# A change to a kernel

A Trainium2 kernel in raw Bass. Each change is traced through the code before it is run; then its result is given, and at the end why.

## The inputs

From the reference program:

~~~python
kernel_name = 'mk_seq_postln_d2_jaxref_r4_4921a9'
~~~

The reference program's inputs, by name, type and shape:

~~~text
L0_attn_x: float32 [8, 512, 256]
L0_attn_conv_w: float32 [3, 256, 4]
L0_attn_conv_b: float32 [3, 256]
L0_attn_wr_w: float32 [3, 256, 256]
L0_attn_wr_b: float32 [3, 256]
L0_attn_wi_w: float32 [3, 256, 256]
L0_attn_wi_b: float32 [3, 256]
L0_attn_log_a: float32 [3, 256]
L0_attn_wo_w: float32 [3, 256, 256]
L0_attn_norm_w: float32 [3, 256]
L0_attn_norm_out_w: float32 [256]
L0_ffn_Wg: float32 [256, 8]
L0_ffn_W1: float32 [8, 256, 512]
L0_ffn_W2: float32 [8, 512, 256]
L1_attn_Wq: float32 [256, 256]
L1_attn_Wk: float32 [256, 256]
L1_attn_Wv: float32 [256, 256]
L1_attn_rel_table: float32 [511, 16]
L1_attn_gamma: float32 [256]
L1_attn_beta: float32 [256]
L1_ffn_router_w: float32 [256, 16]
L1_ffn_router_b: float32 [16]
L1_ffn_w1: float32 [16, 256, 512]
L1_ffn_b1: float32 [16, 512]
L1_ffn_w2: float32 [16, 512, 256]
L1_ffn_b2: float32 [16, 256]
~~~

## The kernel

This version passes the check below. Parts that the changes do not touch are left out, as marked.

~~~python
from contextlib import ExitStack
import numpy as np
import concourse.bass as bass
from concourse import mybir
F32 = mybir.dt.float32
F32R = mybir.dt.float32r
I32 = mybir.dt.int32
ALU = mybir.AluOpType
ACT = mybir.ActivationFunctionType
AX = mybir.AxisListType
P = 128
B, S, D = 8, 512, 256
T = B * S
TILES = T // P
DC = D // P
BANK = 512
LAYERS, TAPS = 3, 4
# ... lines 18 to 21 left out
COL_CONV, COL_CONV_B, COL_R_B, COL_I_B, COL_LOG_A, COL_NORM = 0, TAPS, TAPS + 1, TAPS + 2, TAPS + 3, TAPS + 4
COLS = TAPS + 5
class Stage:
    before = None
    def __init__(self, nc, ctx, tag):
        self.nc, self.ctx, self.tag, self.sems = nc, ctx, tag, []
        self.old, Stage.before = Stage.before, self
# ... lines 29 to 37 left out
    def sb(self, name, shape, dt=F32):
        return self.ctx.enter_context(self.nc.sbuf_tensor(f"{self.tag}_{name}", shape, dt))
    def ps(self, name, shape=(P, BANK), dt=F32):
        return self.ctx.enter_context(self.nc.psum_tensor(f"{self.tag}_{name}", list(shape), dt))
    def sem(self, name):
        sem = self.held.enter_context(self.nc.semaphore(f"{self.tag}_{name}"))
        self.sems.append(sem)
        return sem
# ... lines 46 to 49 left out
        self.eng, self.sem, self.n = eng, sem, 0
    def after(self, ins):
        self.n += 1
        ins.then_inc(self.sem, 1)
        self.eng.wait_ge(self.sem, self.n)
PAIRS = 4
# ... lines 56 to 59 left out
def recurrent_layers(nc, xT, gate_w, cols, h_out):
    with ExitStack() as ctx:
        st = Stage(nc, ctx, "rec")
        H = st.sb("H", [P, DC, B, PAD + S])
        W = st.sb("W", [P, LAYERS, 3, DC, D])
        CV = st.sb("CV", [P, LAYERS, DC, COLS])
        LNA = st.sb("LNA", [P, LAYERS, DC, 4])
# ... lines 67 to 71 left out
        R = st.sb("R", shape)
        I = st.sb("I", shape)
# ... lines 74 to 84 left out
        s_x = [st.sem(f"x_loaded{g}") for g in range(PAIRS)]
        s_w = [st.sem(f"weights_loaded{l}") for l in range(LAYERS)]
# ... lines 87 to 107 left out
        s_dve = st.sem("dve_chain")
# ... lines 109 to 114 left out
        def _(sp):
            for g in range(PAIRS):
                for c in range(DC):
                    sp.dma_start(H[:, c, GB * g:GB * (g + 1), PAD:], xv[:, c, GB * g:GB * (g + 1)]).then_inc(s_x[g], 16)
                if g == 0:
                    sp.dma_start(CV[:].rearrange("p l c k -> p (l c k)"), cols).then_inc(s_cv, 16)
                if g < LAYERS:
                    for m in range(3):
                        sp.dma_start(W[:, g, m], gate_w[g, m].rearrange("(c p) o -> p c o", p=P)).then_inc(s_w[g], 16)
# ... lines 124 to 137 left out
        def _(act):
            own = Chain(act, s_act)
            def conv_start(u):
                l, g = where(u)
                if l == 0:
                    act.wait_ge(s_x[g], 16 * DC)
# ... lines 144 to 148 left out
                for c in range(DC):
                    nc.scalar.activation(XC[u % XCS][:, c], H[:, c, GB * g:GB * (g + 1), PAD:], ACT.Identity,
                                         scale=CV[:, l, c, TAPS - 1:TAPS],
                                         bias=CV[:, l, c, COL_CONV_B:COL_CONV_B + 1]).then_inc(s_conv0, 1)
            def gate(u, m, dst, col):
                l, g = where(u)
                n = 2 * DC * GB * u + DC * GB * m
                for o in range(DC):
                    for b in range(GB):
                        n += 1
                        act.wait_ge(s_gate_mm, n)
                        nc.scalar.activation(dst[:, o, b], gate_ps[(n - 1) % 2][:], ACT.Sigmoid,
                                             bias=CV[:, l, o, col:col + 1]).then_inc(s_gate, 1)
# ... lines 162 to 170 left out
            def squares_of_decay(u):
# ... lines 172 to 175 left out
                for c in range(DC):
                    nc.scalar.activation(A2[u % 2][:, c], R[:, c], ACT.Exp,
                                         scale=LNA[:, l, c, 2:3]).then_inc(s_a2, 1)
# ... lines 179 to 181 left out
            def root(u):
                act.wait_ge(s_v, u + 1)
                own.after(nc.scalar.activation(A2[u % 2][:], A2[u % 2][:], ACT.Ln, scale=-1.0))
                nc.scalar.activation(A2[u % 2][:], A2[u % 2][:], ACT.Exp, scale=0.5).then_inc(s_root, 1)
# ... lines 186 to 193 left out
            def rms(u):
                for b in range(GB):
# ... lines 196 to 200 left out
                    nc.scalar.activation(RS[n % 2][:], RS[n % 2][:], ACT.Exp, scale=-0.5).then_inc(s_rs, 1)
# ... lines 202 to 233 left out
        def _(pe):
            pe.wait_ge(s_const, 5)
            def gate_products(u, first, last):
                l, g = where(u)
                if first == 0:
                    if g == 0:
                        pe.wait_ge(s_w[l], 16 * 3)
# ... lines 241 to 281 left out
        def _(dve):
            own = Chain(dve, s_dve)
            def conv(u):
                l, g = where(u)
                dve.wait_ge(s_conv0, DC * (u + 1))
                for tap in range(TAPS - 1):
                    if tap:
                        dve.wait_ge(s_dve, own.n)
                    for c in range(DC):
# ... lines 291 to 293 left out
                        if tap < TAPS - 2:
                            own.n += 1
                            ins.then_inc(s_dve, 1)
                        else:
                            ins.then_inc(s_conv, 1)
            def decay(u):
                l, g = where(u)
                dve.wait_ge(s_gate, 2 * DC * GB * u + DC * GB)
                for c in range(DC):
                    ins = nc.vector.tensor_scalar(LA[:, c], R[:, c], LNA[:, l, c, 1:2], LOG_MIN_DECAY, ALU.mult, ALU.max)
                    own.n += 1
                    ins.then_inc(s_dve, 1)
                dve.wait_ge(s_dve, own.n)
# ... lines 307 to 311 left out
                nc.vector.tensor_tensor(RT[u % 2][:], M[:, :, :, 1:], M[:, :, :, 0:S], ALU.subtract).then_inc(s_d, 1)
                dve.wait_ge(s_gate, 2 * DC * GB * (u + 1))
                dve.wait_ge(s_conv, DC * (u + 1))
                nc.vector.tensor_tensor(IX[u % 2][:], I[:], XC[u % XCS][:], ALU.mult).then_inc(s_ix, 1)
            def decay_square(u):
                dve.wait_ge(s_a2, DC * (u + 1))
                nc.vector.tensor_scalar(A2[u % 2][:], A2[u % 2][:], 1.0, -1e-6, ALU.subtract, ALU.min).then_inc(s_v, 1)
            def state(u):
# ... lines 320 to 325 left out
                for c in range(DC):
                    for b in range(GB):
                        scan = nc.vector.tensor_tensor_scan(HS[u % 2][:, c, b], RT[u % 2][:, c, b], IX[u % 2][:, c, b],
                                                            0.0, ALU.mult, ALU.add)
                scan.then_inc(s_h, 1)
            def normalise(u):
                l, g = where(u)
                for b in range(GB):
                    n = GB * u + b
                    dve.wait_ge(s_rs, n + 1)
                    for o in range(DC):
                        nc.vector.scalar_tensor_tensor(out=H[:, o, GB * g + b, PAD:], in0=y_ps[b][o][:],
                                                       scalar=CV[:, l, o, COL_NORM:COL_NORM + 1], in1=RS[n % 2][:],
                                                       op0=ALU.mult, op1=ALU.mult).then_inc(s_norm, 1)
# ... lines 340 to 345 left out
            for step in range(UNITS + 1):
                if step < UNITS:
                    decay_square(step)
                if step + 2 < UNITS:
                    conv(step + 2)
                if step < UNITS:
                    state(step)
                if step >= 1:
                    normalise(step - 1)
                if step + 1 < UNITS:
# ... lines 356 to 364 stand in the diff
        X = [st.sb(f"X{k}", [P, QT, D]) for k in range(N)]
        Y = [st.sb(f"Y{k}", [P, QT, D]) for k in range(N)]
# ... lines 367 to 384 stand in the diff
            z_ps = [st.ps(f"z{k}") for k in range(DC)]
        if router is not None:
            E = router.shape[1]
            WG = st.sb("WG", [P, DC, E])
            L_ps = st.ps("L")
# ... lines 390 to 399 stand in the diff
        s_mv1 = st.sem("y_moments")
        s_rstd1 = st.sem("y_rstd")
        s_mv = st.sem("moments")
        s_rstd = st.sem("rstd_ready")
        s_z = st.sem("z_ready")
        s_zt = st.sem("z_transposed")
        s_zc = st.sem("z_transpose_copied")
        s_lg = st.sem("logits_product")
        s_st = [st.sem(f"z_stored{k}") for k in range(N)]
# ... lines 409 to 415 stand in the diff
        def channels(a, q):
            return a.rearrange("(c p) t -> p c t", p=P)[:, :, QT * P * q:QT * P * (q + 1)]
        @block.sync
        def _(sp):
            def load(q):
                if rms_w is not None:
                    if q >= 2:
# ... lines 423 to 445 stand in the diff
                load(q)
# ... lines 447 to 459 stand in the diff
        @block.gpsimd
# ... lines 461 to 478 stand in the diff
                pe.wait_ge(s_yt_in[q % 2], 16 * (q // 2 + 1))
                for pair in range(QT // 2):
                    n = QT // 2 * q + pair
                    if n >= QT:
                        pe.wait_ge(s_y, 2 * (n - QT + 1))
                    for t in range(2):
                        j = 2 * pair + t
                        for c in range(DC):
                            at = t * D + c * P
                            mm = nc.tensor.transpose(y_ps[n % QT][:, at:at + P], YT[q % 2][:, c, j * P:(j + 1) * P], ident[:])
                    mm.then_inc(s_yt, 1)
            def z_transposes(q):
                pe.wait_ge(s_z, QT * (q + 1))
                for c in range(DC):
                    if q >= 1:
                        pe.wait_ge(s_zc, DC * (q - 1) + c + 1)
                    for j in range(QT):
                        mm = nc.tensor.transpose(z_ps[c][:, j * P:(j + 1) * P], Y[q % N][:, j, c * P:(c + 1) * P], ident[:])
# ... lines 497 to 505 left out
            if router is not None:
                pe.wait_ge(s_w, 16 * weights)
            for step in range(GROUPS + T_LAG + 1):
                if rms_w is not None and step < GROUPS:
                    y_transposes(step)
                if transposed and 0 <= step - T_LAG < GROUPS:
                    z_transposes(step - T_LAG)
                if router is not None and step - T_LAG >= 1:
                    logit_products(step - T_LAG - 1)
        @block.scalar
        def _(act):
            own = Chain(act, s_act)
            act.preload_act_table_set("natural_log_exp_and_others")
            act.wait_ge(s_eps, 3)
            def inverse_root(dst, src, bias, scale, done):
                own.after(nc.scalar.activation(dst, src, ACT.Ln, bias=bias, scale=scale))
                nc.scalar.activation(dst, dst, ACT.Exp, scale=-0.5).then_inc(done, 1)
            def first(q):
                k = q % N
                if q >= N and (rms_w is not None or affine is not None):
                    act.wait_ge(s_sum, q - N + 1)
                if rms_w is not None:
                    for j in range(QT):
                        n = QT // 2 * q + j // 2
                        act.wait_ge(s_yt, n + 1)
                        own.after(nc.scalar.activation(junk[:], y_ps[n % QT][:, (j % 2) * D:(j % 2 + 1) * D], ACT.Square,
                                                       accum_out=rstd1[:, k, j]))
                    inverse_root(rstd1[:, k], rstd1[:, k], eps[:, 1:2], 1.0 / D, s_rstd1)
# ... lines 534 to 544 stand in the diff
                if router is not None and q >= 2:
                    act.wait_ge(s_lg, q - 1)
# ... lines 547 to 559 stand in the diff
            def moments(src, stat, out, q, done):
                for j in range(QT):
                    own.n += 1
                    nc.vector.bn_stats(stat[:, q % N, j], src[:, j]).then_inc(s_dve, 1)
                dve.wait_ge(s_dve, own.n)
                for j in range(QT):
                    own.n += 1
                    ins = nc.vector.bn_aggr(out[:, q % N, j], stat[:, q % N, j])
                    if j < QT - 1:
                        ins.then_inc(s_dve, 1)
                own.n -= 1
                dve.wait_ge(s_dve, own.n)
                ins.then_inc(done, 1)
            def y_moments(q):
                dve.wait_ge(s_x[q % N], loads * (q // N + 1))
# ... lines 575 to 585 stand in the diff
                    dve.wait_ge(s_rstd1, q + 1)
                    if q >= N:
                        dve.wait_ge(s_st[k], 16 * (q // N))
                        if transposed:
                            dve.wait_ge(s_zt, DC * (q - N + 1))
# ... lines 591 to 627 stand in the diff
def identity(nc, ident, s_zero):
    with nc.Block() as block:
        @block.gpsimd
        def _(pool):
            nc.gpsimd.memset(ident[:], 0.0).then_inc(s_zero, 1)
            pool.wait_ge(s_zero, 1)
            nc.gpsimd.affine_select(out=ident[:], in_=ident[:], compare_op=ALU.not_equal, fill=1.0, base=0,
                                    pattern=[[-1, P]], channel_multiplier=1)
# ... lines 636 to 640 left out
def constants(nc, C, s):
    with nc.Block() as block:
        @block.gpsimd
        def _(pool):
            nc.gpsimd.iota(C["iota"][:], [[1, C["iota"].shape[1]]], base=0, channel_multiplier=0,
                           allow_small_or_imprecise_dtypes=True)
            nc.gpsimd.iota(C["token"][:], [[P, TILES]], base=1, channel_multiplier=1, allow_small_or_imprecise_dtypes=True)
            nc.gpsimd.memset(C["ones"][:], 1.0).then_inc(s, 1)
            nc.gpsimd.memset(C["below"][:], 1.0).then_inc(s, 1)
            pool.wait_ge(s, 2)
            nc.gpsimd.affine_select(out=C["below"][:], in_=C["below"][:], compare_op=ALU.is_gt, fill=0.0, base=0,
                                    pattern=[[1, P]], channel_multiplier=-1)
BITS = 30
def route(nc, tag, E, K, C, logits, bias, comb_out, TOK, TE, background=(), zeroed=()):
    NT = slot_tiles(E, K)
    CAP = T // E
    with ExitStack() as ctx:
        st = Stage(nc, ctx, tag)
        big = [P, E, TILES]
# ... lines 660 to 668 left out
        LB = st.sb("LB", [P, TILES, E])
        CB = st.sb("CB", [P, TILES, E])
# ... lines 671 to 712 left out
        s_comb = st.sem("weights_ready")
# ... lines 714 to 717 left out
        s_st = st.sem("weights_stored")
        s_dve = st.sem("dve_chain")
        block = ctx.enter_context(nc.Block())
        TURNS = TILES * K // SLOTS_AT_ONCE
        flat = lambda t: t[:].rearrange("p e j -> p (e j)")
        over_j = lambda t: t.unsqueeze(2).to_broadcast(big)
        over_e = lambda t: t.unsqueeze(1).to_broadcast(big)
        @block.sync
        def _(sp):
            if bias is not None:
                sp.dma_start(BI[:], bias.partition_broadcast(P)).then_inc(s_b, 16)
            if zeroed:
                sp.wait_ge(s_zeros, 1)
# ... lines 731 to 739 stand in the diff
        def _(pool):
            if zeroed:
                nc.gpsimd.memset(zeros[:], 0.0).then_inc(s_zeros, 1)
            nc.gpsimd.memset(KEEP[:], 1.0).then_inc(s_set, 1)
            nc.gpsimd.iota(WE[:, :, 0], [[-1, E]], base=E, channel_multiplier=0, allow_small_or_imprecise_dtypes=True).then_inc(s_set, 1)
            nc.gpsimd.memset(onesE[:], 1.0).then_inc(s_set, 1)
            pool.wait_ge(s_set, 1)
            nc.gpsimd.memset(KEEP[:, :, 0:1], 0.0).then_inc(s_set, 1)
            for dst, src, loaded in background:
                pool.dma_start(dst, src).then_inc(loaded, 16)
            st.clear_old(pool)
        @block.scalar
# ... lines 752 to 757 stand in the diff
            def count(rhs, n):
                step[0] += 1
                pe.wait_ge(s_mask, step[0])
                nc.tensor.matmul(cnt_ps[:, 0:n], C["ones"][:], rhs, start=True, stop=True).then_inc(s_count, 1)
            def ranks(mask):
                step[0] += 1
                pe.wait_ge(s_mask, step[0])
                nc.tensor.matmul(rank_ps[:, 0:E * TILES], C["below"][:], flat(mask), start=True, stop=True)
                nc.tensor.matmul(tot_ps[:, 0:E * TILES], C["ones"][:], flat(mask), start=True, stop=True).then_inc(s_count, 1)
            if K == 1:
                with pe.Fori(0, BITS // 2) as i:
                    pe.wait_ge(s_mask, i + 1)
                    nc.tensor.matmul(cnt_ps[:, 0:3 * E], C["ones"][:], cnt3[:].rearrange("p c e -> p (c e)"),
# ... lines 771 to 775 left out
            def fill(g, half, first=False, last=False):
                pe.wait_ge(s_oh, g + 1)
                for r in range(SLOTS_AT_ONCE):
                    pe.wait_ge(s_loh, g * SLOTS_AT_ONCE + (r + 1))
                    nc.tensor.matmul(tok_ps[:, 0:NT], LOH[half][:, r], HOH[half][:, r],
                                     start=first and r == 0, stop=last and r == SLOTS_AT_ONCE - 1).then_inc(s_free, 1)
            for g in range(2):
                fill(g, g, first=g == 0)
# ... lines 784 to 789 left out
        def _(dve):
            own = Chain(dve, s_dve)
            v = nc.vector
            step = [0]
            def after(ins):
                own.after(ins)
# ... lines 796 to 810 left out
            if bias is not None:
                dve.wait_ge(s_b, 16)
                after(v.tensor_tensor(LB[:], logits[:], BI[:].unsqueeze(1).to_broadcast([P, TILES, E]), ALU.add))
                src = LB
            else:
                src = logits
            after(v.tensor_reduce(m1[:], src[:], AX.X, ALU.max))
            v.tensor_tensor(LB[:], src[:], m1[:].unsqueeze(2).to_broadcast([P, TILES, E]), ALU.subtract).then_inc(s_sub, 1)
# ... lines 819 to 822 left out
            if K == 1:
# ... lines 824 to 826 left out
                with dve.Fori(0, BITS // 2) as i:
                    n0 = own.n
                    v.tensor_tensor(cand[:], thr[:].unsqueeze(1).to_broadcast([P, 3, E]), bits[:], ALU.bitwise_or).then_inc(s_dve, 1)
                    dve.wait_ge(s_dve, i * 7 + (n0 + 1))
                    v.tensor_tensor(A3[:], PR[:].unsqueeze(1).to_broadcast([P, 3, E, TILES]),
                                    cand[:].bitcast(F32).unsqueeze(3).to_broadcast([P, 3, E, TILES]), ALU.is_ge).then_inc(s_dve, 1)
                    dve.wait_ge(s_dve, i * 7 + (n0 + 2))
                    v.tensor_reduce(cnt3[:], A3[:], AX.X, ALU.add).then_inc(s_mask, 1)
                    dve.wait_ge(s_count, i + 1)
                    v.tensor_scalar(need3[:].rearrange("p c e -> p (c e)"), cnt_ps[:, 0:3 * E], float(CAP), None, ALU.is_ge).then_inc(s_dve, 1)
                    dve.wait_ge(s_dve, i * 7 + (n0 + 3))
                    v.tensor_reduce(need[:], need3[:].rearrange("p c e -> p e c"), AX.X, ALU.add).then_inc(s_dve, 1)
                    dve.wait_ge(s_dve, i * 7 + (n0 + 4))
                    v.tensor_tensor(pick[:], need[:], bits[:, 0], ALU.mult).then_inc(s_dve, 1)
                    dve.wait_ge(s_dve, i * 7 + (n0 + 5))
                    v.tensor_tensor(thr[:], thr[:], pick[:], ALU.bitwise_or).then_inc(s_dve, 1)
                    v.tensor_scalar(bits[:], bits[:], 2, None, ALU.logical_shift_right).then_inc(s_dve, 1)
                    dve.wait_ge(s_dve, i * 7 + (n0 + 7))
# ... lines 845 to 861 left out
                v.tensor_tensor(CB[:].rearrange("p j e -> p e j"), OH[0][:], PR[:], ALU.mult).then_inc(s_comb, 1)
            else:
# ... lines 864 to 874 left out
                v.tensor_tensor(CB[:], CB[:], m2[:].unsqueeze(2).to_broadcast([P, TILES, E]), ALU.mult).then_inc(s_comb, 1)
# ... lines 876 to 895 left out
            def one_hots(g, half):
# ... lines 897 to 902 left out
                for r in range(SLOTS_AT_ONCE):
                    k, j = (0, bass.ds(g * SLOTS_AT_ONCE + r, 1)) if K == 1 else (r, bass.ds(g, 1))
                    v.tensor_scalar(LOH[half][:, r], C["iota"][:, 0:P], LO[:, k, j], C["token"][:, j],
                                    ALU.is_equal, ALU.mult).then_inc(s_loh, 1)
# ... lines 907 to 920 left out
def experts(nc, tag, E, K, xe, TOK, TE, W1, W2, w_loaded, ident, outs, biases=None):
    NT = slot_tiles(E, K)
    R = 2 * SLOTS_AT_ONCE
    with ExitStack() as ctx:
        st = Stage(nc, ctx, tag)
# ... lines 926 to 929 left out
        Y = [st.sb(f"Y{r}", [P, D]) for r in range(R)]
# ... lines 931 to 949 left out
        s_y = st.sem("rows_ready")
# ... lines 951 to 953 left out
        def _(sp):
            if biases is not None:
                sp.dma_start(B1[:], biases[0].rearrange("e f -> (e f)").partition_broadcast(P)).then_inc(s_bias, 16)
                sp.dma_start(B2[:], biases[1].rearrange("e f -> (e f)").partition_broadcast(P)).then_inc(s_bias, 16)
        @block.gpsimd
        def _(pool):
# ... lines 960 to 963 left out
            def gather(n):
                if n >= R:
                    pool.wait_ge(s_y, n - R + 1)
# ... lines 967 to 970 left out
            def scatter(n):
                if K > 1 and n >= 2:
                    pool.wait_ge(s_sc[(n - 2) % R], 16 * ((n - 2) // R + 1))
                pool.wait_ge(s_y, n + 1)
                settle()
                nc.gpsimd.indirect_dma_start(out=outs[n % len(outs)], out_offset=bass.IndirectOffsetOnAxis(ap=TOK[:, n:n + 1], axis=0),
                                             in_=Y[n % R][:], in_offset=None, bounds_check=last_token, oob_is_err=False,
                                             compute_op=ALU.add if K > 1 else ALU.bypass).then_inc(s_sc[n % R], 16)
# ... lines 979 to 991 left out
        def _(pe):
# ... lines 993 to 1013 left out
            def rows(n, r, e):
                pe.wait_ge(s_ht, n + 1)
                wait(pe, s_y, n - 1)
# ... lines 1017 to 1043 left out
        def _(act):
# ... lines 1045 to 1057 left out
            def gate(n, r, g):
                e = act.value_load(TE[0:1, bass.ds(n, 1)], min_val=0, max_val=E - 1)
                if biases is None:
                    act.wait_ge(s_y_mm, n + 1)
                    wait(act, s_sc[r], g * 16)
                    src = y_ps[r % 2]
                else:
                    act.wait_ge(s_yb, n + 1)
                    src = Y[r]
                nc.scalar.activation(Y[r][:], src[:], ACT.Copy, scale=XG[r][:, bass.ds(e + D, 1)]).then_inc(s_y, 1)
# ... lines 1068 to 1083 left out
        def _(dve):
            def hidden_bias(n, r):
# ... lines 1086 to 1090 left out
                nc.vector.tensor_tensor(HB[r % 2][:], h_ps[r % 2][:], B1[:, bass.ds(e * F, F)], ALU.add).then_inc(s_hb, 1)
# ... lines 1092 to 1095 left out
            def out_bias(n, r, g):
# ... lines 1097 to 1101 left out
                nc.vector.tensor_tensor(Y[r][:], y_ps[r % 2][:], B2[:, bass.ds(e * D, D)], ALU.add).then_inc(s_yb, 1)
# ... lines 1103 to 1124 left out
def projections(nc, xT, wq, wk, wv, qk, V):
    with ExitStack() as ctx:
        st = Stage(nc, ctx, "prj")
        W = st.sb("W", [P, 3, DC, D])
        X = [st.sb(f"X{k}", [P, DC, S]) for k in range(2)]
# ... lines 1130 to 1133 left out
        s_w = st.sem("weights_loaded")
        s_x = [st.sem(f"x_loaded{k}") for k in range(2)]
# ... lines 1136 to 1140 left out
        s_st = [st.sem(f"qk_stored{k}") for k in range(2)]
# ... lines 1142 to 1144 left out
        def _(sp):
            for m, w in enumerate((wq, wk, wv)):
                sp.dma_start(W[:, m], w.rearrange("(c p) o -> p c o", p=P)).then_inc(s_w, 16)
            def store(b):
                for part, (tile, ready) in enumerate(((HI, s_hi), (LO, s_lo))):
                    sp.wait_ge(ready, NP * (b + 1))
                    for m in range(2):
                        dst = qk[m, part].rearrange("(c p) t -> p c t", p=P)[:, :, b * S:(b + 1) * S]
                        sp.dma_start(dst, tile[b % 2][:, m].bitcast(F32)).then_inc(s_st[b % 2], 16)
            for b in range(B):
# ... lines 1155 to 1157 left out
                sp.dma_start(X[b % 2][:], xT.rearrange("(c p) t -> p c t", p=P)[:, :, b * S:(b + 1) * S]).then_inc(s_x[b % 2], 16)
# ... lines 1159 to 1161 left out
            for k in range(2):
                sp.wait_ge(s_st[k], 64 * B // 2)
# ... lines 1164 to 1168 left out
        def _(pe):
            pe.wait_ge(s_w, 48)
            for b in range(B):
                pe.wait_ge(s_x[b % 2], 16 * (b // 2 + 1))
# ... lines 1173 to 1192 left out
        def _(act):
            for b in range(B):
                if b >= 2:
                    act.wait_ge(s_st[b % 2], 64 * (b // 2))
# ... lines 1197 to 1205 left out
        def _(dve):
            for b in range(B):
                if b >= 2:
                    dve.wait_ge(s_st[b % 2], 64 * (b // 2))
                for n in range(NP):
                    dve.wait_ge(s_hi, NP * b + n + 1)
                    nc.vector.tensor_tensor(LO[b % 2][:, n // DC, n % DC], qk_ps[n][:],
                                            HI[b % 2][:, n // DC, n % DC].bitcast(F32), ALU.subtract).then_inc(s_lo, 1)
def relative_part(nc, rel, V, ident, out, background=()):
    with ExitStack() as ctx:
        st = Stage(nc, ctx, "rel")
# ... lines 1217 to 1219 left out
        OUT = st.sb("OUT", [P, TILES, D])
# ... lines 1221 to 1228 left out
        s_st = st.sem("stored")
        block = ctx.enter_context(nc.Block())
        @block.sync
        def _(sp):
            sp.dma_start(G[:], rel).then_inc(s_g, 16)
            for half in range(2):
                sp.wait_ge(s_c, H // 2 * (half + 1))
                at = slice(half * D // 2, (half + 1) * D // 2)
                sp.dma_start(out.rearrange("(j p) d -> p j d", p=P)[:, :, at], OUT[:, :, at]).then_inc(s_st, 16)
            sp.wait_ge(s_st, 32)
        @block.gpsimd
        def _(pool):
            for dst, src, loaded in background:
                pool.dma_start(dst, src).then_inc(loaded, 16)
            st.clear_old(pool)
        @block.tensor
        def _(pe):
            pe.wait_ge(s_g, 16)
            for h in range(H + 1):
                if h < H:
                    if h >= 2:
                        pe.wait_ge(s_o, h - 1)
                    for kc in range(KC):
                        a0, b0 = 8 * (KC - 1 - kc), H - 1 - h
                        if h == 0:
# ... lines 1254 to 1257 left out
                if h >= 1:
# ... lines 1259 to 1262 left out
                    for qc in range(KC):
                        mm = nc.tensor.transpose(t_ps[g % 2][:, qc * P:(qc + 1) * P], O[g % 2][:, qc * P:(qc + 1) * P], ident[:])
# ... lines 1265 to 1287 left out
def attention(nc, qk, V, ident, rel_out, out):
    with ExitStack() as ctx:
        st = Stage(nc, ctx, "att")
        Q = [st.sb(f"Q{k}", [P, 2, S], F32R) for k in range(STACKS)]
        K = [st.sb(f"K{k}", [P, 2, S], F32R) for k in range(STACKS)]
# ... lines 1293 to 1321 left out
        s_dve = st.sem("dve_chain")
        s_st = [st.dge_sem(f"stored{k}") for k in range(2)]
# ... lines 1324 to 1342 left out
        def tokens(a, b):
            return a.rearrange("(j p) d -> p j d", p=P)[:, KC * b:KC * (b + 1), :]
        @block.sync
        def _(sp):
            for n in range(NGROUPS):
# ... lines 1348 to 1351 left out
                if g == 2:
                    if b >= 2:
                        sp.wait_ge(s_st[b % 2], 16 * (b // 2))
                    sp.dma_start(OUT[b % 2][:], tokens(rel_out, b)).then_inc(s_rel[b % 2], 16)
        @block.gpsimd
        def _(pool):
# ... lines 1358 to 1367 left out
            def add(n):
                b, g = where(n)
                pool.wait_ge(s_tmp, n + 1)
                if g == 0:
                    pool.wait_ge(s_rel[b % 2], 16 * (b // 2 + 1))
                o = OUT[b % 2][:, :, g * HG * DH:(g + 1) * HG * DH]
                nc.gpsimd.tensor_tensor(o, o, TMP[n % 2][:].rearrange("p k h d -> p k (h d)"), ALU.add).then_inc(s_o, 1)
                if g == PER - 1:
                    pool.wait_ge(s_o, n + 1)
                    pool.dma_start(tokens(out, b), OUT[b % 2][:]).then_inc(s_st[b % 2], 16)
# ... lines 1378 to 1383 left out
            for k in range(2):
                pool.wait_ge(s_st[k], 16 * B // 2)
# ... lines 1386 to 1473 left out
        def _(act):
# ... lines 1475 to 1485 left out
            for i in range(TWO):
# ... lines 1487 to 1489 left out
                for kc in range(KC):
                    for half in range(2):
                        act.wait_ge(s_stm, 2 * (i * KC + kc) + half + 1)
                        nc.scalar.activation(PT[n % 2][:, 2 * half + p, kc], st_ps[half][:], ACT.Exp, scale=SCALE).then_inc(s_p, 1)
# ... lines 1494 to 1500 left out
        def _(dve):
            own = Chain(dve, s_dve)
            def maximum(i, qc):
# ... lines 1504 to 1508 left out
                nc.vector.tensor_reduce(MX[n % 2][:, qc, :, p], s_ps[m % 2][:], AX.X, ALU.max).then_inc(s_mx, 1)
            def split(n):
# ... lines 1511 to 1514 left out
                nc.vector.tensor_tensor(MS[n % 2][:, :, :, 1], MX[n % 2][:], MS[n % 2][:, :, :, 0].bitcast(F32),
                                        ALU.subtract).then_inc(s_ms, 1)
            def scale(n):
# ... lines 1518 to 1522 left out
                nc.vector.tensor_tensor(TMP[n % 2][:], x[:, :, :, 0:DH], RC[n % 2][:].to_broadcast([P, KC, HG, DH]),
                                        ALU.mult).then_inc(s_tmp, 1)
# ... lines 1525 to 1546 left out
def expert_loads(W1, W2, w1, w2, E, loaded):
    loads = []
    for e in range(E):
        if W1 is not None:
            loads.append((W1[:, e * W_EXPERT:(e + 1) * W_EXPERT].rearrange("p (c f) -> p c f", c=DC),
                          w1[e].rearrange("(c p) f -> p c f", p=P), loaded))
        if W2 is not None:
            loads.append((W2[:, e * W_EXPERT:(e + 1) * W_EXPERT].rearrange("p (c f) -> p c f", c=FC),
                          w2[e].rearrange("(c p) f -> p c f", p=P), loaded))
    return loads
def two_layers(nc, xT, x, gate_w, cols, norm_out_w, wg0, w1_0, w2_0, wq, wk, wv, rel, gamma, beta,
               router_w, router_b, w1_1, b1, w2_1, b2, out):
    E0, E1, K1 = w1_0.shape[0], w1_1.shape[0], 4
    def dram(name, shape):
        return nc.dram_tensor(name, shape, F32).ap()
    hT = dram("recurrent_T", (D, T))
    x1 = dram("x1", (T, D + E0))
    moe0 = dram("moe0", (T, D))
    x2 = dram("x2", (T, D))
    x2T = dram("x2_T", (D, T))
    qk = dram("qk_pairs", (2, 2, D, T))
    att_rel = dram("attention_bias_part", (T, D))
    att = dram("attention", (T, D))
    x3 = dram("x3", (T, D + E1))
    moe1 = [dram(f"moe1_{k}", (T, D)) for k in range(2)]
    Stage.before = None
    whole = ExitStack()
    s_ident, s_patterns, s_w0, s_w1 = (whole.enter_context(nc.semaphore(name)) for name in (
        "ident_zeroed", "patterns_set", "experts0_loaded", "experts1_loaded"))
    with ExitStack() as ctx:
        def sb(c, name, shape, dt=F32):
            return c.enter_context(nc.sbuf_tensor(name, shape, dt))
        NT0, NT1 = slot_tiles(E0, 1), slot_tiles(E1, K1)
        ident = sb(ctx, "ident", [P, P])
        C = {"iota": sb(ctx, "iota", [P, max(NT0, NT1)]), "token": sb(ctx, "token", [P, TILES]),
             "ones": sb(ctx, "ones", [P, P]), "below": sb(ctx, "below", [P, P])}
        TOK = sb(ctx, "TOK", [P, NT1], I32)
        TE = sb(ctx, "TE", [1, NT1], I32)
        identity(nc, ident, s_ident)
        constants(nc, C, s_patterns)
        recurrent_layers(nc, xT, gate_w, cols, hT)
# ... lines 1588 to 1612 stand in the diff
    import concourse.bacc as _bacc
    from concourse import mybir as _mybir
    from concourse.bass_utils import run_bass_kernel_spmd as _run
    a = {k: _np.asarray(v) for k, v in inputs.items()}
    def channels(name):
        return a[name].reshape(LAYERS, DC, P, -1).transpose(2, 0, 1, 3)
    x = a["L0_attn_x"].reshape(T, D)
    gate_w = _np.stack([a["L0_attn_wr_w"], a["L0_attn_wi_w"], a["L0_attn_wo_w"]], 1).transpose(0, 1, 3, 2)
# ... lines 1621 to 1627 left out
    arrays = {
        "xT": x.T, "x": x, "gate_w": gate_w, "cols": cols.reshape(P, -1), "norm_out_w": a["L0_attn_norm_out_w"],
        "wg0": a["L0_ffn_Wg"], "w1_0": a["L0_ffn_W1"], "w2_0": a["L0_ffn_W2"],
        "wq": a["L1_attn_Wq"], "wk": a["L1_attn_Wk"], "wv": a["L1_attn_Wv"], "rel": rel,
        "gamma": a["L1_attn_gamma"], "beta": a["L1_attn_beta"],
        "router_w": a["L1_ffn_router_w"], "router_b": a["L1_ffn_router_b"],
        "w1_1": a["L1_ffn_w1"], "b1": a["L1_ffn_b1"], "w2_1": a["L1_ffn_w2"], "b2": a["L1_ffn_b2"],
# ... lines 1635 to 1645 left out
~~~

## The check

Each version is built for the chip and then run in the instruction-level simulator with its race detector on. The run must end, and the outputs must be finite and agree with the reference within bounds. A version can fail by a data race, a semaphore race, a deadlock, NaN or inf, wrong values, a read of memory that it has not written, or a refusal by the build. The simulator fills memory that was never written with NaN and refuses most reads of bytes that still belong to an earlier tile.

## Change 1, to the kernel above

~~~diff
--- before.py
+++ after.py
@@ -356,9 +356,10 @@
                     decay(step + 1)
 QT = 4
 GROUPS = TILES // QT
-T_LAG = 3
-def join(nc, tag, x, ys, out, ident, *, yT=None, rms_w=None, affine=None, outT=None, router=None, logits=None, bufs=GROUPS,
-         background=()):
+T_LAG = 2
+AHEAD = 2
+def join(nc, tag, x, ys, outs, ident, *, yT=None, rms_w=None, affine=None, plus=None, outT=None, router=None, logits=None,
+         bufs=GROUPS):
     N = bufs
     with ExitStack() as ctx:
         st = Stage(nc, ctx, tag)
@@ -367,18 +368,19 @@
         stats = st.sb("stats", [P, N, QT, 6])
         mv = st.sb("mv", [P, N, QT, 2])
         rstd = st.sb("rstd", [P, N, QT, 1])
+        shift = st.sb("shift", [P, N, QT, 1])
         eps = st.sb("eps", [P, 3])
         if rms_w is not None or affine is not None:
             stats1 = st.sb("stats1", [P, N, QT, 6])
             mv1 = st.sb("mv1", [P, N, QT, 2])
             rstd1 = st.sb("rstd1", [P, N, QT, 1])
-            WB = st.sb("WB", [P, 2, D])
+            shift1 = st.sb("shift1", [P, N, QT, 1])
+        if rms_w is not None or affine is not None or plus is not None:
+            WB = st.sb("WB", [P, D])
         if rms_w is not None:
             YT = [st.sb(f"YT{k}", [P, DC, QT * P]) for k in range(2)]
             junk = st.sb("junk", [P, D])
             y_ps = [st.ps(f"y{k}") for k in range(QT)]
-        if ys is not None and len(ys) > 1:
-            Y2 = [st.sb(f"Y2{k}", [P, QT, D]) for k in range(N)]
         transposed = outT is not None or router is not None
         if transposed:
             ZT = [st.sb(f"ZT{k}", [P, DC, QT * P]) for k in range(2)]
@@ -390,10 +392,12 @@
         s_x = [st.sem(f"x_loaded{k}") for k in range(N)]
         s_yt_in = [st.sem(f"yT_loaded{k}") for k in range(2)]
         s_w = st.sem("weights_loaded")
-        weights = (rms_w is not None) + 2 * (affine is not None) + (router is not None)
+        weights = (rms_w is not None) + (affine is not None) + (plus is not None) + (router is not None)
         s_eps = st.sem("eps_ready")
-        s_y2 = st.sem("ys_added")
-        s_xb = st.sem("beta_added")
+        s_shift1 = st.sem("y_shift")
+        s_yn = st.sem("y_normalised")
+        s_shift = st.sem("shift_ready")
+        s_plus = st.sem("next_residual_ready")
         s_yt = st.sem("y_transposed")
         s_y = st.sem("y_ready")
         s_sum = st.sem("sum_ready")
@@ -409,7 +413,7 @@
         s_tt = [st.sem(f"zT_stored{k}") for k in range(2)]
         s_act = st.sem("act_chain")
         s_dve = st.sem("dve_chain")
-        loads = 16 * (1 + (len(ys) if ys is not None else 0))
+        loads = 16 * (1 + (ys is not None))
         block = ctx.enter_context(nc.Block())
         def tokens(a, q):
             return a.rearrange("(j p) d -> p j d", p=P)[:, QT * q:QT * (q + 1), :]
@@ -423,23 +427,23 @@
                         sp.wait_ge(s_yt, QT // 2 * (q - 1))
                     sp.dma_start(YT[q % 2][:], channels(yT, q)).then_inc(s_yt_in[q % 2], 16)
                 if q >= N:
-                    sp.wait_ge(s_st[q % N], 16 * (q // N))
+                    sp.wait_ge(s_st[q % N], 16 * len(outs) * (q // N))
                     if transposed:
                         sp.wait_ge(s_zt, DC * (q - N + 1))
                 sp.dma_start(X[q % N][:], tokens(x, q)).then_inc(s_x[q % N], 16)
                 if ys is not None:
-                    for dst, y in zip((Y, Y2)[0:len(ys)] if len(ys) > 1 else (Y,), ys):
-                        sp.dma_start(dst[q % N][:], tokens(y, q)).then_inc(s_x[q % N], 16)
+                    sp.dma_start(Y[q % N][:], tokens(ys, q)).then_inc(s_x[q % N], 16)
             def store_T(q):
                 if outT is not None:
                     sp.wait_ge(s_zc, DC * (q + 1))
                     sp.dma_start(channels(outT, q), ZT[q % 2][:]).then_inc(s_tt[q % 2], 16)
             load(0)
             if rms_w is not None:
-                sp.dma_start(WB[:, 0], rms_w.partition_broadcast(P)).then_inc(s_w, 16)
+                sp.dma_start(WB[:], rms_w.partition_broadcast(P)).then_inc(s_w, 16)
             if affine is not None:
-                sp.dma_start(WB[:, 0], affine[1].partition_broadcast(P)).then_inc(s_w, 16)
-                sp.dma_start(WB[:, 1], affine[2].partition_broadcast(P)).then_inc(s_w, 16)
+                sp.dma_start(WB[:], affine[1].partition_broadcast(P)).then_inc(s_w, 16)
+            if plus is not None:
+                sp.dma_start(WB[:], plus.partition_broadcast(P)).then_inc(s_w, 16)
             if router is not None:
                 sp.dma_start(WG[:], router.rearrange("(c p) e -> p c e", p=P)).then_inc(s_w, 16)
             for q in range(1, N - 1):
@@ -447,13 +451,18 @@
             for q in range(GROUPS):
                 if q + N - 1 < GROUPS:
                     load(q + N - 1)
-                sp.wait_ge(s_z, QT * (q + 1))
-                sp.dma_start(tokens(out, q), Y[q % N][:]).then_inc(s_st[q % N], 16)
+                if plus is not None:
+                    sp.wait_ge(s_plus, q + 1)
+                    sp.dma_start(tokens(outs[0], q), X[q % N][:]).then_inc(s_st[q % N], 16)
+                else:
+                    sp.wait_ge(s_z, QT * (q + 1))
+                    for out in outs:
+                        sp.dma_start(tokens(out, q), Y[q % N][:]).then_inc(s_st[q % N], 16)
                 if q >= 1:
                     store_T(q - 1)
             store_T(GROUPS - 1)
             for k in range(N):
-                sp.wait_ge(s_st[k], 16 * GROUPS // N)
+                sp.wait_ge(s_st[k], 16 * len(outs) * GROUPS // N)
             if outT is not None:
                 for k in range(2):
                     sp.wait_ge(s_tt[k], 16 * GROUPS // 2)
@@ -461,18 +470,7 @@
         def _(pool):
             for k, value in enumerate((LN_EPS, RMS_EPS, affine[0] if affine is not None else LN_EPS)):
                 nc.gpsimd.memset(eps[:, k:k + 1], value).then_inc(s_eps, 1)
-            for dst, src, loaded in background:
-                pool.dma_start(dst, src).then_inc(loaded, 16)
             st.clear_old(pool)
-            if affine is not None:
-                pool.wait_ge(s_w, 16 * weights)
-                for q in range(GROUPS):
-                    pool.wait_ge(s_x[q % N], loads * (q // N + 1))
-                    nc.gpsimd.tensor_tensor(X[q % N][:], X[q % N][:], WB[:, 1:2].to_broadcast([P, QT, D]), ALU.add).then_inc(s_xb, 1)
-            if ys is not None and len(ys) > 1:
-                for q in range(GROUPS):
-                    pool.wait_ge(s_x[q % N], loads * (q // N + 1))
-                    nc.gpsimd.tensor_tensor(Y[q % N][:], Y[q % N][:], Y2[q % N][:], ALU.add).then_inc(s_y2, 1)
         @block.tensor
         def _(pe):
             def y_transposes(q):
@@ -534,11 +532,23 @@
                 if affine is not None:
                     act.wait_ge(s_mv1, q + 1)
                     inverse_root(rstd1[:, k], mv1[:, k, :, 1:2], eps[:, 2:3], 1.0, s_rstd1)
+            def y_normalise(q):
+                k = q % N
+                act.wait_ge(s_shift1, q + 1)
+                for j in range(QT):
+                    nc.scalar.activation(Y[k][:, j], Y[k][:, j], ACT.Identity, scale=rstd1[:, k, j],
+                                         bias=shift1[:, k, j]).then_inc(s_yn, 1)
             def second(q):
                 act.wait_ge(s_mv, q + 1)
                 if q >= N:
                     act.wait_ge(s_z, QT * (q - N + 1))
                 inverse_root(rstd[:, q % N], mv[:, q % N, :, 1:2], eps[:, 0:1], 1.0, s_rstd)
+            def normalise(q):
+                k = q % N
+                act.wait_ge(s_shift, q + 1)
+                for j in range(QT):
+                    nc.scalar.activation(Y[k][:, j], Y[k][:, j], ACT.Identity, scale=rstd[:, k, j],
+                                         bias=shift[:, k, j]).then_inc(s_z, 1)
             def copies(q):
                 if outT is not None and q >= 2:
                     act.wait_ge(s_tt[q % 2], 16 * (q // 2))
@@ -547,13 +557,20 @@
                 for c in range(DC):
                     act.wait_ge(s_zt, DC * q + c + 1)
                     nc.scalar.copy(ZT[q % 2][:, c], z_ps[c][:, 0:QT * P]).then_inc(s_zc, 1)
-            for step in range(GROUPS + T_LAG):
-                if step < GROUPS:
-                    first(step)
-                if 0 <= step - 1 < GROUPS:
-                    second(step - 1)
-                if transposed and step >= T_LAG:
-                    copies(step - T_LAG)
+            for t in range(-AHEAD, GROUPS + T_LAG):
+                if affine is not None:
+                    if 0 <= t + 2 < GROUPS:
+                        first(t + 2)
+                    if 0 <= t + 1 < GROUPS:
+                        y_normalise(t + 1)
+                elif rms_w is not None and 0 <= t + 1 < GROUPS:
+                    first(t + 1)
+                if 0 <= t < GROUPS:
+                    second(t)
+                if 0 <= t - 1 < GROUPS:
+                    normalise(t - 1)
+                if transposed and t >= T_LAG:
+                    copies(t - T_LAG)
         @block.vector
         def _(dve):
             own = Chain(dve, s_dve)
@@ -575,11 +592,11 @@
                 if q >= N:
                     dve.wait_ge(s_rstd1, q - N + 1)
                 moments(Y[q % N], stats1, mv1, q, s_mv1)
+            def minus(out, mean, scale):
+                return nc.vector.scalar_tensor_tensor(out=out, in0=mean, scalar=-1.0, in1=scale, op0=ALU.mult, op1=ALU.mult)
             def add(q):
                 k = q % N
                 dve.wait_ge(s_x[k], loads * (q // N + 1))
-                if ys is not None and len(ys) > 1:
-                    dve.wait_ge(s_y2, q + 1)
                 if q >= N:
                     dve.wait_ge(s_rstd, q - N + 1)
                 if rms_w is not None:
@@ -591,37 +608,41 @@
                     for j in range(QT):
                         n = QT // 2 * q + j // 2
                         nc.vector.scalar_tensor_tensor(out=Y[k][:, j], in0=y_ps[n % QT][:, (j % 2) * D:(j % 2 + 1) * D],
-                                                       scalar=rstd1[:, k, j], in1=WB[:, 0], op0=ALU.mult, op1=ALU.mult).then_inc(s_y, 1)
+                                                       scalar=rstd1[:, k, j], in1=WB[:], op0=ALU.mult, op1=ALU.mult).then_inc(s_y, 1)
                     dve.wait_ge(s_y, QT * (q + 1))
                 if affine is not None:
-                    dve.wait_ge(s_mv1, q + 1)
-                    dve.wait_ge(s_rstd1, q + 1)
-                    for j in range(QT):
-                        own.n += 1
-                        nc.vector.tensor_scalar(Y[k][:, j], Y[k][:, j], mv1[:, k, j, 0:1], rstd1[:, k, j],
-                                                ALU.subtract, ALU.mult).then_inc(s_dve, 1)
-                    dve.wait_ge(s_dve, own.n)
-                    own.after(nc.vector.tensor_tensor(Y[k][:], Y[k][:], WB[:, 0:1].to_broadcast([P, QT, D]), ALU.mult))
-                    dve.wait_ge(s_xb, q + 1)
+                    dve.wait_ge(s_yn, QT * (q + 1))
+                    own.after(nc.vector.tensor_tensor(Y[k][:], Y[k][:], WB[:].unsqueeze(1).to_broadcast([P, QT, D]), ALU.mult))
                 nc.vector.tensor_tensor(Y[k][:], X[k][:], Y[k][:], ALU.add).then_inc(s_sum, 1)
                 dve.wait_ge(s_sum, q + 1)
                 moments(Y[k], stats, mv, q, s_mv)
-            def normalise(q):
+            def y_shift(q):
+                k = q % N
+                dve.wait_ge(s_mv1, q + 1)
+                dve.wait_ge(s_rstd1, q + 1)
+                minus(shift1[:, k], mv1[:, k, :, 0:1], rstd1[:, k]).then_inc(s_shift1, 1)
+            def z_shift(q):
                 k = q % N
                 dve.wait_ge(s_mv, q + 1)
                 dve.wait_ge(s_rstd, q + 1)
-                for j in range(QT):
-                    nc.vector.tensor_scalar(Y[k][:, j], Y[k][:, j], mv[:, k, j, 0:1], rstd[:, k, j],
-                                            ALU.subtract, ALU.mult).then_inc(s_z, 1)
+                minus(shift[:, k], mv[:, k, :, 0:1], rstd[:, k]).then_inc(s_shift, 1)
+            def next_residual(q):
+                dve.wait_ge(s_z, QT * (q + 1))
+                nc.vector.tensor_tensor(X[q % N][:], Y[q % N][:], WB[:].unsqueeze(1).to_broadcast([P, QT, D]), ALU.add).then_inc(s_plus, 1)
             if weights:
                 dve.wait_ge(s_w, 16 * weights)
-            for step in range(GROUPS + 2):
-                if affine is not None and step < GROUPS:
-                    y_moments(step)
-                if 0 <= step - 1 < GROUPS:
-                    add(step - 1)
-                if step >= 2:
-                    normalise(step - 2)
+            for t in range(-AHEAD, GROUPS + AHEAD):
+                if affine is not None:
+                    if 0 <= t + 2 < GROUPS:
+                        y_moments(t + 2)
+                    if 0 <= t + 1 < GROUPS:
+                        y_shift(t + 1)
+                if 0 <= t < GROUPS:
+                    add(t)
+                if 0 <= t - 1 < GROUPS:
+                    z_shift(t - 1)
+                if plus is not None and 0 <= t - 2 < GROUPS:
+                    next_residual(t - 2)
             if router is not None:
                 dve.wait_ge(s_lg, GROUPS)
                 nc.vector.tensor_copy(logits[:].rearrange("p j e -> p (j e)"), L_ps[:, 0:TILES * E]).then_inc(s_dve, 1)
@@ -731,9 +752,8 @@
             for out in zeroed:
                 for j in range(0, TILES, QT):
                     sp.dma_start(out[j * P:(j + QT) * P, :].rearrange("(j p) d -> p j d", p=P), zeros[:]).then_inc(s_clear, 16)
-            sp.wait_ge(s_comb, 1)
-            sp.dma_start(comb_out.rearrange("(j p) e -> p j e", p=P), CB[:]).then_inc(s_st, 16)
-            sp.wait_ge(s_st, 16)
+            for dst, src, loaded in background:
+                sp.dma_start(dst, src).then_inc(loaded, 16)
             if zeroed:
                 sp.wait_ge(s_clear, 16 * TILES // QT * len(zeroed))
         @block.gpsimd
@@ -752,6 +772,9 @@
         def _(act):
             act.wait_ge(s_sub, 1)
             nc.scalar.activation(LB[:], LB[:], ACT.Exp).then_inc(s_exp, 1)
+            act.wait_ge(s_comb, 1)
+            act.dma_start(comb_out.rearrange("(j p) e -> p j e", p=P), CB[:]).then_inc(s_st, 16)
+            act.wait_ge(s_st, 16)
         @block.tensor
         def _(pe):
             step = [0]
@@ -1588,25 +1611,22 @@
         with ExitStack() as layer:
             W1, W2 = (sb(layer, f"W{k}_0", [P, E0 * W_EXPERT]) for k in (1, 2))
             logits = sb(layer, "logits0", [P, TILES, E0])
-            join(nc, "n0", x, None, x1[:, 0:D], ident, yT=hT, rms_w=norm_out_w, router=wg0, logits=logits)
+            join(nc, "n0", x, None, [x1[:, 0:D]], ident, yT=hT, rms_w=norm_out_w, router=wg0, logits=logits)
             route(nc, "r0", E0, 1, C, logits, None, x1[:, D:], TOK[:, 0:NT0], TE[:, 0:NT0],
                   expert_loads(W1, W2, w1_0, w2_0, E0, s_w0))
             experts(nc, "f0", E0, 1, x1, TOK, TE, W1, W2, [(s_w0, 32 * E0)], ident, [moe0])
-        join(nc, "n1", x1[:, 0:D], [moe0], x2, ident, outT=x2T)
+        join(nc, "n1", x1[:, 0:D], moe0, [x2], ident, outT=x2T, plus=beta)
         with ExitStack() as layer:
             V = sb(layer, "V", [P, TILES, H, VW])
             projections(nc, x2T, wq, wk, wv, qk, V)
             relative_part(nc, rel, V, ident, att_rel)
             attention(nc, qk, V, ident, att_rel, att)
+        logits = sb(ctx, "logits1", [P, TILES, E1])
+        join(nc, "n2", x2, att, [x3[:, 0:D], moe1[0]], ident, affine=(1e-3, gamma), router=router_w, logits=logits)
         W1, W2 = (sb(ctx, f"W{k}_1", [P, E1 * W_EXPERT]) for k in (1, 2))
-        with ExitStack() as layer:
-            logits = sb(layer, "logits1", [P, TILES, E1])
-            join(nc, "n2", x2, [att], x3[:, 0:D], ident, affine=(1e-3, gamma, beta), router=router_w, logits=logits,
-                 bufs=GROUPS // 2, background=expert_loads(W1, None, w1_1, w2_1, E1, s_w1))
-            route(nc, "r1", E1, K1, C, logits, router_b, x3[:, D:], TOK, TE,
-                  expert_loads(None, W2, w1_1, w2_1, E1, s_w1), moe1)
+        route(nc, "r1", E1, K1, C, logits, router_b, x3[:, D:], TOK, TE, expert_loads(W1, W2, w1_1, w2_1, E1, s_w1), moe1[1:])
         experts(nc, "f1", E1, K1, x3, TOK, TE, W1, W2, [(s_w1, 32 * E1)], ident, moe1, (b1, b2))
-    join(nc, "n3", x3[:, 0:D], moe1, out, None)
+    join(nc, "n3", moe1[0], moe1[1], [out], None)
     whole.close()
 def kernel(**inputs):
     import numpy as _np
~~~

### Trace

1. The diff, hunk by hunk.
- Constants: `T_LAG` 3→2, new `AHEAD = 2`; `join` takes a list `outs` and `plus`, and loses `background`.
- Buffers: new `shift`, `shift1`; `WB` becomes `[P, D]`; `Y2` goes.
- Semaphores: `weights` recounted; `s_y2`, `s_xb` replaced by `s_shift1`, `s_yn`, `s_shift`, `s_plus`; `loads` is 16 or 32.
- SP: `s_st` waits scale by `len(outs)`; with `plus` it stores `X` after `s_plus`, else `Y` to every out.
- Pool in `join`: background DMAs and both adds removed.
- ACT: new `y_normalise`, `normalise`, new step loop.
- DVE: `minus`, `y_shift`, `z_shift`, `next_residual`, new loop.
- `route`: SP issues `background`; the `CB` store moves to ACT.
- `two_layers`: n1 gets `plus=beta`; n2 writes `x3[:, 0:D]` and `moe1[0]` with default `bufs`; r1 zeroes `moe1[1:]`; n3 adds `moe1[0]` and `moe1[1]`.

2. Sizes: T=4096, TILES=32, GROUPS=8. All four joins now have N=8, so every `q >= N` branch is dead and no X, Y or stat slot is reused. Final `s_st[k]` waits: 16·2·8//8=32 in n2 (two stores), 16 elsewhere (one store). The counts match.

3. Values. n1 stores `X = Y + WB` = z+beta into x2; `x2T` comes from Y, so the projections still see z. n2 forms X + yn·gamma = z+beta+yn·gamma, as before. `y·rstd + (−mean·rstd)` equals `(y−mean)·rstd`. `moe1[0]` starts at x3 instead of 0, and `scatter` uses `ALU.add` for K=4, so n3 sums x3 plus both halves. `weights` is 2 (n0), 1 (n1), 2 (n2), 0 (n3), equal to the `s_w` DMAs, and each join loads `WB` once. The arithmetic is unchanged up to rounding.

4. Can ACT and DVE wait on each other in n2? ACT at t runs first(t+2), y_normalise(t+1), second(t), normalise(t−1), copies(t−2). DVE at t runs y_moments(t+2), y_shift(t+1), add(t), z_shift(t−1).
- t=−2: y_moments(0) gives `s_mv1`=1; first(0) gives `s_rstd1`=1.
- t=−1: y_shift(0) needs `s_rstd1`≥1, met; y_normalise(0) gives `s_yn`=4.
- t=0: add(0) needs `s_yn`≥4 from ACT t=−1; second(0) follows it.
- t=1: z_shift(0) needs second(0) from ACT t=0; normalise(0) gives `s_z`=4.
- DVE depends only on earlier ACT steps. ACT's last t is 9, copies(7); normalise(7) is at t=8; DVE's last t is 9, next_residual(7). Every group is covered.

5. PE with `T_LAG=2` in n0. PE at step s runs y_transposes(s), z_transposes(s−2), logit_products(s−3). z_transposes(0) at s=2 needs normalise(0), ACT t=1. Before it ACT runs first(2), needing y_transposes(2), issued earlier in s=2, and second(1), needing add(1). y_transposes(2), n=4,5, waits `s_y`≥2,4 from add(0). first(3) needs PE s=3, which follows z_transposes(0), already released. copies(q) waits `s_lg`≥q−1 from PE step q+1, before z_transposes(q) at q+2. z_transposes(q) waits copies(q−1), ACT t=q+1, after normalise(q). No cycle forms. The `y_ps` readers stay apart: add(q) waits `s_rstd1`≥q+1, and bank reuse waits `s_y`.

6. Data order of the new accesses.
- y_normalise(q) writes Y after `s_shift1`, which DVE raises after waiting `s_mv1`, itself after the `bn_stats` reads.
- add waits `s_yn`≥4(q+1) before the multiply.
- normalise(q) waits `s_shift`; z_shift waited `s_mv` and `s_rstd`. Its `rstd` pointer was written by ACT's Exp, whose `s_rstd` increment DVE waited on, so the same-engine read is ordered through DVE.
- next_residual writes X[q] after `s_z`≥4(q+1), long after `dve.wait_ge(s_sum, q + 1)`; SP stores X after `s_plus`. PE only reads Y alongside.
- Each new semaphore has one incrementing engine. `shift[:, k, j]` is a `[P,1]` fp32 SBUF bias.

7. Removed Pool blocks take their waits on `s_w` and `s_x` with them; DVE keeps both. The `Stage` body behind `st.clear_old` is partly left out.

8. SBUF. n2 now holds X+Y = 16×4 KiB = 64 KiB, but `W1`, `W2` are allocated after it. r1 adds only `logits1`, which was already live. No risk of overflow shows.

9. `route`, SP. Background DMAs raise `s_w0` or `s_w1`, and `experts` waits `32 * E0` or `32 * E1`, the full count of one set of loads. The ACT store waits `s_comb` and then `s_st`≥16; ACT is a legal HWDGE issuer, and its Exp is issued earlier. `moe1[0]` is written in n2 and awaited there; `moe1[1]` is awaited through `s_clear`, 16·32//4·1=128 for 8 DMAs.

10. `route`, Pool. Is the old background loop gone? The kernel prints, in the Pool block after `nc.gpsimd.memset(KEEP[:, :, 0:1], 0.0)`, the lines `for dst, src, loaded in background: pool.dma_start(dst, src).then_inc(loaded, 16)`. The hunk at 731 ends at `@block.gpsimd` (lines 731 to 739), and the next starts at 752 inside `@block.scalar`. The offsets confirm it: 731→752 is +21, the hunk shrinks 9→8, and 752→772 is +20. No line between is removed. The Pool loop stays.

11. The consequence in r0, met first. `expert_loads(W1, W2, ...)` gives 2·E0 loads. SP issues each, and Pool issues each again. For expert 0, `W1[:, 0:W_EXPERT]` is written by an SP DMA and by a Pool DMA. SP has no wait before its loop in r0 (`bias` is None, `zeroed` is empty), and Pool waits only `s_set`≥1. The Trainium skill, "DMA: Bandwidth & Descriptors", states that only a wait on the completion semaphore orders two DMAs; none stands here. These are two unordered writes to the same SBUF bytes, identical in value.

12. The semaphore side. `s_w0` now climbs to 64·E0 while `experts` waits for 32·E0. That count can be met by a mix from both queues, for example both copies of the first half of the loads, with later weights not yet landed. That wait sits in `experts`, whose waiting lines are left out; it comes after r0, while the double write occurs in r0 on every schedule. The semaphore is also raised from both a hardware and a software queue; the Trainium skill does not say the build refuses that. r1 repeats the same fault on `s_w1`.

13. Weighing. The `join` rewrite closes on order, counts and values. The fault is in `route`: every expert weight is loaded twice by unordered DMAs. First comes the write-write race on `W1_0`/`W2_0` in r0, certain on every schedule; second the ambiguous wait on `s_w0`, which would be the report if the detector flags the increments before the writes; a build refusal for the shared semaphore is least supported. The forecast is a failure by data race.

Verdict before the run: it fails with a data race (chance of passing: 10 in 100).

### Result

The version failed with a data race.

~~~text
RaceCondition: Single-core race (core 0)
WRITE(W1_0) without proper synchronization with prior op WRITE(W1_0) that updates experts0_loaded to 16, but this WRITE only waited on experts0_loaded >= 0. Both are SDMA packets (numbered per (queue, engine) ring, over the whole run, in the order their producers registered them): prior is packets on HWDGE queue of SP (qSPDynamicHW) engines 0,1,2,3,4,5,6,7,8,9,10,11,12,13,14,15 (#52 on engine 0); current is packets on SWDGE queue 0 (qPoolDynamic) engines 0,1,2,3,4,5,6,7,8,9,10,11,12,13,14,15 (#0 on engine 0): different DMA queues, and nothing but a waited semaphore orders packets across queues [cut]
Prior Instruction I-2557 :  SP DMACopy out=[dt.float32@W1_0_set:[[8192, 128], [512, 2], [1, 512]]] in=[dt.float32@in_w1_0_set:[[512, 128], [65536, 2], [1, 512]]] queue=qSPDynamicHW mode=Copy oob_is_err=True cce_op=AluOpType.bypass single_packet=False ant_dge_precooked=True  update:S[experts0_loaded]+=16
Current Instruction I-2580 :  PL DMACopy out=[dt.float32@W1_0_set:[[8192, 128], [512, 2], [1, 512]]] in=[dt.float32@in_w1_0_set:[[512, 128], [65536, 2], [1, 512]]] queue=qPoolDynamic mode=Copy oob_is_err=True cce_op=AluOpType.bypass single_packet=False ant_dge_precooked=False  update:S[experts0_loaded]+=16
~~~

## Trying a fix

Step 11 found this: prior I-2557 is SP's `W1_0` load raising `experts0_loaded` to 16; current I-2580, Pool's duplicate, waited only >= 0. The message is cut after "across queues". A repair must leave one issuer; dropping Pool's loop keeps the move to SP.

~~~diff
--- before.py
+++ after.py
@@ -766,6 +766,4 @@
             pool.wait_ge(s_set, 1)
             nc.gpsimd.memset(KEEP[:, :, 0:1], 0.0).then_inc(s_set, 1)
-            for dst, src, loaded in background:
-                pool.dma_start(dst, src).then_inc(loaded, 16)
             st.clear_old(pool)
         @block.scalar
~~~

Each expert slice is then written once, and `s_w0` and `s_w1` end at 32·E0 and 32·E1, the counts that `experts` is given. The same edit mends r0 and r1; `relative_part` is called without background loads. The race stopped the run in r0, so the later joins, r1 and the sum seeded into `moe1[0]` are still untested, and left-out lines could hide a second fault. A pass is likelier than not. Chance of passing: 82 in 100.

The patched version passed the check.

The run confirms that SP as the sole issuer of the expert loads closes the race, and that the rewritten joins, r1 and the sum seeded into `moe1[0]` pass behind it; the patched version was not run on a chip. The patch cures the fault and gives up nothing of the change, since the loads stay on SP. The Pool loop in `relative_part` needs no mending: its one call passes no background loads. That a repair "must leave one issuer" is too strict: a wait that holds the second set of loads until the first has landed, with a semaphore of its own for each set and `experts` waiting for both, would also order the writes, though each weight would still be loaded twice (not run).

## Why change 1 failed

Across DMA queues only a waited semaphore orders packets. The message states this rule, and the Trainium skill, "DMA: Bandwidth & Descriptors", agrees that the completion semaphore is the ordering a kernel has. Before the change the Pool loop was the sole issuer of these loads in `route`, so each slice had one writer. The change gave SP the same loop and left Pool's in place, with no wait between the two.

On a chip the two writes carry identical bytes. The doubled count is the harm: the same skill page reports waits met early when DMAs in flight share a semaphore, so `experts` could read weights that have not landed (not run).

The trace in hindsight. The forecast was right. Step 10 decided it: it found the Pool `background` loop untouched by the diff, and step 11 named the pair that the message reports. One clause of step 3 is false: not each join loads `WB` once, since n3 has no `rms_w`, `affine` or `plus` and loads none. In step 8, "r1 adds only `logits1`" is false as well: `route` also allocates `LB` and `CB`. Neither bears on the result.

The failing run settles two doubts from steps 12 and 13: the build accepted one semaphore raised from both queues, and the write pair is reported before the ambiguous wait on `s_w0`. That wait and the repeat in r1 were not reached in it. The patched version passed, which bears out step 13's reading that the `join` rewrite closes. Steps 7 and 12 rested on left-out lines: the body of `clear_old` and the weight wait in `experts`.

To carry over. When a change moves DMA issue to another engine's block, search the whole function for the old loop, since it may lie outside every hunk. Then count the writers of each destination and the total increments against the waited value.
